# A change to a kernel

A Trainium2 kernel in Tile. Each change is traced through the code before it is run; then its result is given, and at the end why.

## The inputs

From the reference program:

~~~python
kernel_name = 'mk_seq_postln_d1_jaxref_r4_66ff6c'
~~~

The reference program's inputs, by name, type and shape:

~~~text
L0_attn_hidden_states: float32 [1, 2048, 512]
L0_attn_w_qa: float32 [384, 512]
L0_attn_q_a_ln_w: float32 [384]
L0_attn_w_qb: float32 [3072, 384]
L0_attn_w_kva: float32 [192, 512]
L0_attn_kv_a_ln_w: float32 [128]
L0_attn_w_kvb: float32 [4096, 128]
L0_attn_w_o: float32 [512, 2048]
L0_ffn_weight: float32 [512, 512]
L0_ffn_scale_weight: float32 [512]
L0_ffn_bias: float32 [512]
~~~

## The kernel

This version passes the check below. Parts that the changes do not touch are left out, as marked.

~~~python
import math
from contextlib import ExitStack
import concourse.bass as bass
import concourse.tile as tile
from concourse import mybir
from concourse._compat import with_exitstack
from concourse.masks import make_identity
F16 = mybir.dt.float16
BF16 = mybir.dt.bfloat16
F32 = mybir.dt.float32
F32R = mybir.dt.float32r
AF = mybir.ActivationFunctionType
ALU = mybir.AluOpType
AX = mybir.AxisListType
PSUM = bass.MemoryType.PSUM
DRAM = bass.MemoryType.DRAM
P = 128
S = 2048
HID = 512
H = 16
LT = 3
KT = 4
NB = 4
QB = 512
NPAIR = H // 2
SM_SCALE = 192 ** -0.5
V_UP = 1024.0
P_UP = 16384.0
NEG = -1.0e30
def chunks(nk):
    if nk <= 512:
        return [[(0, max(nk, 256))]]
    if nk <= 1024:
        return [[(0, nk // 2), (nk // 2, nk // 2)]]
    if nk == 1152:
        return [[(0, 384), (384, 384)], [(768, 384)]]
    r = nk - 1024
    if r <= 512:
        return [[(0, 512), (512, 512)], [(1024, r)]]
    return [[(0, 512), (512, 512)], [(1024, r // 2), (1024 + r // 2, r // 2)]]
@with_exitstack
def mla_block(ctx: ExitStack, tc: tile.TileContext, a, out):
    nc = tc.nc
    ET = mybir.EngineType
    dram = ctx.enter_context(tc.tile_pool(name="dram", bufs=1, space=DRAM))
    const = ctx.enter_context(tc.tile_pool(name="const", bufs=1))
    small = ctx.enter_context(tc.tile_pool(name="small", bufs=6))
    def move(queue, dst, src):
        queue.dma_start(dst.bitcast(F32), src.bitcast(F32))
    def split(ps, h, l, scale=None):
        if scale is None:
            nc.scalar.activation(h, ps, AF.Copy)
            nc.vector.tensor_tensor(l, ps, h.bitcast(F32), ALU.subtract)
        else:
            nc.scalar.activation(h, ps, AF.Copy, scale=scale)
            nc.vector.scalar_tensor_tensor(l, ps, scale, h.bitcast(F32), ALU.mult, ALU.subtract)
    cq_d = [dram.tile([P, 2, LT, QB], F32R, name=f"cq_d{b}") for b in range(NB)]
    wq_d = [dram.tile([P, 2, LT, 512], F32R, name=f"wq_d{g}") for g in range(4)]
    wpe_d = [dram.tile([P, 2, LT, 256], F32R, name=f"wpe_d{g}") for g in range(4)]
    ot_d = [[dram.tile([P, 4, 256], F32, name=f"ot_d{b}_{p}") for p in range(NPAIR)] for b in range(NB)]
    ident = const.tile([P, P], F32, name="ident")
    make_identity(nc, ident)
    identb = const.tile([P, P], BF16, name="identb")
    nc.vector.tensor_copy(identb, ident)
    maskb = const.tile([P, P], BF16, name="maskb")
    nc.gpsimd.dma_start(maskb, a["mask"])
    ones = const.tile([P, 1], F32, name="ones")
    nhalf = const.tile([P, 4], F32, name="nhalf")
    nc.vector.memset(nhalf, -0.5)
    nc.scalar.activation(ones, nhalf[:, 0:1], AF.Copy, scale=-2.0)
    qln = const.tile([P, LT], F32, name="qln")
    nc.scalar.dma_start(qln, a["qln"])
    kvln = const.tile([P, 1], F32, name="kvln")
    nc.scalar.dma_start(kvln, a["kvln"])
    kvln_o = const.tile([P, 1], F32, name="kvln_o")
    nc.vector.tensor_scalar_mul(kvln_o, kvln, 1.0 / (V_UP * P_UP))
    rq = const.tile([P, S // P], F32, name="rq")
    ctx_kv = ctx.enter_context(ExitStack())
    ctx.enter_context(tc.tile_pool(name="pad_l", bufs=1)).tile([P, 8], F32, name="pad_l")
    kv = ctx_kv.enter_context(tc.tile_pool(name="kv", bufs=1))
    Kn = kv.tile([P, 2, S], F32R, name="Kn")
    Kp = kv.tile([P, 2, S], F32R, name="Kp")
    V = [kv.tile([P, 2, 4, P], F16, name=f"V{b}") for b in range(NB)]
    with tc.tile_pool(name="ps_w", bufs=1, space=PSUM) as ps_w:
        ramp = V[3][:, 0].rearrange("p t d -> p (t d)")
        nc.vector.memset(ramp, 0.0)
        idle = ps_w.tile([P, 512], F32, name="idle")
        for _ in range(10):
            nc.tensor.matmul(idle, ramp[:, :P], ramp, start=True, stop=True)
    ctx.enter_context(tc.tile_pool(name="pad_r", bufs=1, side="right")).tile([P, 8], F32, name="pad_r")
    blk = ctx.enter_context(tc.tile_pool(name="blk", bufs=2, side="right"))
    ctx_p = ctx.enter_context(ExitStack())
    prj = ctx_p.enter_context(tc.tile_pool(name="prj", bufs=1, side="right"))
    psum = {}
    ctx_a = ctx.enter_context(ExitStack())
    psum["m"] = ctx_a.enter_context(tc.tile_pool(name="ps_m0", bufs=4, space=PSUM, side="right"))
    psum["s"] = ctx_a.enter_context(tc.tile_pool(name="ps_s0", bufs=2, space=PSUM))
    blk0 = ctx_a.enter_context(tc.tile_pool(name="blk0", bufs=1))
    pa = ctx_a.enter_context(tc.tile_pool(name="pa", bufs=1))
    pa2 = ctx_a.enter_context(tc.tile_pool(name="pa2", bufs=2))
    def split_tile(raw, n, name, step):
        h = pa.tile([P, KT, n], F32R, name=f"{name}_h")
        l = pa.tile([P, KT, n], F32R, name=f"{name}_l")
        for i in range(0, KT, step):
            split(raw[:, i : i + step], h[:, i : i + step], l[:, i : i + step])
        return h, l
    A, B, C, D = (K[:, :, c : c + 512] for c in (1536, 1024) for K in (Kn, Kp))
# ... lines 108 to 112 left out
    def weights_q(g, direct=None):
        if direct is None:
            wk = pa.tile([P, 4, P], F32, tag="wk", name=f"wk{g}")
# ... lines 116 to 118 left out
        for lt in range(LT):
            sc = qln[:, lt : lt + 1]
            if direct is None:
                raw = pa2.tile([P, 256], F32, tag="wraw", name=f"rpe{g}_{lt}", bufs=4)
# ... lines 123 to 129 left out
            else:
                to = pa2.tile([P, 2, 256], F32R, tag="st", name=f"wpst{g}_{lt}", bufs=3)
            split(raw, to[:, 0], to[:, 1], sc)
            move(nc.sync, wpe_d[g][:, :, lt], to)
        for lt in range(LT):
            sc = qln[:, lt : lt + 1]
            if direct is None:
                raw = pa2.tile([P, 4, P], F32, tag="wraw", name=f"wqb{g}_{lt}", bufs=4)
# ... lines 138 to 140 left out
            ps = psum["m"].tile([P, 512], F32, tag="m", name=f"ps_wq{g}_{lt}")
# ... lines 142 to 147 left out
            else:
                to = direct[0][:, :, lt]
                st = pa2.tile([P, 2, 256], F32R, tag="st", name=f"wst{g}_{lt}", bufs=3)
# ... lines 151 to 155 left out
    def value_output(p, pool, tag):
        wvo = state["wvo"][p]
        for j in range(2):
            ps = pool.tile([P, HID], F32, tag=tag, name=f"ps_wo{2 * p + j}")
            nc.tensor.matmul(ps, state["wv"][:, 2 * p + j], state["wo"][2 * p + j], start=True, stop=True)
            split(ps, wvo[:, 0, j, :], wvo[:, 1, j, :], kvln_o)
            yield
    def value_outputs(pairs, pool, tags):
        todo = [(p, j, tag) for p, tag in zip(pairs, tags) for j in range(2)]
        tiles = [pool.tile([P, HID], F32, tag=tag, name=f"ps_wo{2 * p + j}") for p, j, tag in todo]
        for (p, j, tag), ps in zip(todo, tiles):
            nc.tensor.matmul(ps, state["wv"][:, 2 * p + j], state["wo"][2 * p + j], start=True, stop=True)
        for (p, j, tag), ps in zip(todo, tiles):
            split(ps, state["wvo"][p][:, 0, j, :], state["wvo"][p][:, 1, j, :], kvln_o)
    def rsqrt(dst, ms, n, eps):
        t = small.tile([P, 4], F32, tag="rs", name="rs_t")
        nc.gpsimd.tensor_scalar_add(t[:, :n], ms, eps)
        nc.gpsimd.tensor_tensor(dst, t[:, :n], nhalf[:, :n], ALU.pow)
    def project_x(hb, wkv, wqa, direct=None, raws=None):
        b, o = hb // 2, (hb % 2) * 256
        half = slice(o, o + 256)
        xh = pa2.tile([P, KT, 256], F32R, tag="xh", name=f"xh{hb}")
        xl = pa2.tile([P, KT, 256], F32R, tag="xl", name=f"xl{hb}")
        for kt in range(0, KT, 2):
            if raws is None:
                xr = pa2.tile([P, 2, 256], F32, tag="wraw", name=f"xr{hb}_{kt}", bufs=4)
# ... lines 182 to 185 left out
        csk = pa.tile([P, 2, 2, 64], F32, tag="csk", name=f"csk{hb}")
# ... lines 187 to 189 left out
        for i in range(2):
            ps = psum["m"].tile([P, 512], F32, tag="m", name=f"ps_kv{hb}_{i}")
# ... lines 192 to 197 left out
            junk = pa2.tile([P, P], F32, tag="junk", name="junk")
            ms = small.tile([P, 1], F32, tag="ms", name="ms")
            nc.scalar.activation(junk, ps[:, :P], AF.Square, scale=P ** -0.5, accum_out=ms)
            rot = pa2.tile([P, 2, 64], F32, tag="rot", name="rot")
# ... lines 202 to 204 left out
            rk = small.tile([P, 2], F32, tag="rk", name="rk")
            rsqrt(rk[:, 0:1], ms, 1, 1e-6)
            nk = pa2.tile([P, P], F32, tag="nk", name="nk")
            nc.vector.tensor_scalar(nk, ps[:, :P], rk[:, 0:1], None, ALU.mult)
            kp = pa2.tile([P, 2, 64], F32, tag="kp", name="kp")
# ... lines 210 to 219 left out
        acc = pa2.tile([P, 256], F32, tag="acc", name=f"acc{hb}")
        for lt in range(LT):
            ps = psum["m"].tile([P, 512], F32, tag="m", name=f"ps_cq{hb}_{lt}")
# ... lines 223 to 229 left out
            if direct is None:
                st = pa2.tile([P, 2, 256], F32R, tag="st", name=f"cqst{hb}_{lt}", bufs=3)
                split(ps[:, :256], st[:, 0], st[:, 1])
                move(nc.sync, cq_d[b][:, :, lt, half], st)
            else:
                split(ps[:, :256], direct[:, 0, lt, half], direct[:, 1, lt, half])
            sq = pa2.tile([P, 256], F32, tag="sq", bufs=1, name=f"sq{hb}_{lt}") if lt else acc
            nc.scalar.activation(sq, ps[:, :256], AF.Square, scale=(LT * P) ** -0.5)
            if lt:
                nc.vector.tensor_tensor(acc, acc, sq, ALU.add)
            if lt == 1:
                pt = psum["m"].tile([P, 2, 2, P], F32, tag="m", name=f"ps_kt{hb}")
                for i, (nk, kp) in enumerate(flip):
                    nc.tensor.transpose(pt[:, 0, i, :], nk, ident)
                    nc.tensor.transpose(pt[:, 1, i, :], kp.rearrange("p a d -> p (a d)"), ident)
                cols = slice(hb * 256, (hb + 1) * 256)
                for k_, K in ((0, Kn), (1, Kp)):
                    split(pt[:, k_].rearrange("p a c -> p (a c)"), K[:, 0, cols], K[:, 1, cols])
            yield
        norms.append((hb, acc))
    norms = []
    def query_norms():
        while norms:
            hb, acc = norms.pop()
            ps = psum["m"].tile([P, 512], F32, tag="m", name=f"ps_rq{hb}")
            for t in range(2):
                nc.tensor.matmul(ps[:, t : t + 1], acc[:, t * P : (t + 1) * P], ones, start=True, stop=True)
            msq = small.tile([P, 2], F32, tag="msq", name="msq")
            nc.vector.tensor_copy(msq, ps[:, :2])
            rc = rq[:, 2 * hb : 2 * hb + 2]
            rsqrt(rc, msq, 2, 1e-6)
            nc.gpsimd.tensor_scalar_mul(rc, rc, SM_SCALE)
    state = {"queue": nc.gpsimd}
    later = []
    def put_off(dst, src, n=0):
        if state["queue"] is nc.gpsimd:
            nc.gpsimd.dma_start(dst, src)
        else:
            later.append([n, dst, src])
    def put_in(all=False):
        kept = []
        for n, dst, src in later:
            if n == 0 or all:
                nc.sync.dma_start(dst, src)
            else:
                kept.append([n - 1, dst, src])
        later[:] = kept
    def load_block(b):
        if b == NB:
            return
        cq = prj.tile([P, 2, LT, QB], F32R, tag="cq", name=f"cq{b}")
        if b:
            move(state["queue"], cq, cq_d[b])
        cs = prj.tile([P, 2, QB], F32, tag="cs", name=f"cs{b}")
        (state["queue"] if b else nc.sync).dma_start(cs, a["csq"][b])
        state["cq"], state["cs"] = cq, cs
    def load_wq(b, p):
        if b == NB:
            return
        w = state["wq", b, p] = prj.tile([P, 2, LT, 256], F32R, tag="wq", name=f"wq{b}_{p}")
        c0 = (p % 2) * 256
        move(state["queue"], w, wq_d[p // 2][:, :, :, c0 : c0 + 256])
    def load_wpe(b, g):
        if b == NB:
            return
        w = state["wpe", b, g] = prj.tile([P, 2, LT, 256], F32R, tag="wpe", name=f"wpe{b}_{g}")
        move(state["queue"], w, wpe_d[g])
    def project_pe(b, g, direct=None):
        if direct is None and ("wpe", b, g) not in state:
# ... lines 299 to 301 left out
        prod = prj.tile([P, 2, 2, QB], F32, tag="prod", name=f"prod{b}_{g}")
        for x in range(2):
            ps = psum["m"].tile([P, QB], F32, tag="m", name=f"ps_pe{b}_{g}_{x}")
# ... lines 305 to 321 left out
        ph = prj.tile([P, 2, QB], F32R, tag="ph", name=f"ph{b}_{g}")
        nc.scalar.activation(ph, rp, AF.Copy)
        pe = blk.tile([P, 4, QB], F32R, tag="pe", name=f"pe{b}_{g}")
# ... lines 325 to 338 left out
    def project_nope(b, p, direct=None):
# ... lines 340 to 343 left out
        qn = blk.tile([P, 2, 2, QB], F32R, tag="qn", name=f"qn{b}_{p}")
        for j in range(2):
            ps = psum["m"].tile([P, QB], F32, tag="m", name=f"ps_qn{b}_{p}_{j}")
            n = 0
            for lt in range(LT):
                for i, k in ((0, 0), (0, 1), (1, 0)):
# ... lines 350 to 352 left out
                    n += 1
            split(ps, qn[:, 0, j, :], qn[:, 1, j, :], kvln)
            if j == 1:
                state["qn", b, p] = qn
                if b or p == NPAIR - 1:
                    load_wq(*((b, p + 1) if p + 1 < NPAIR else (b + 1, 0)))
                if p == NPAIR - 1:
                    load_block(b + 1)
            yield
    def project(b, p):
        if p % 2 == 0:
            yield from project_pe(b, p // 2)
        yield from project_nope(b, p)
    def score(ps, c0, w, b, p, j, qt, masked):
        qs = slice(qt * P, (qt + 1) * P)
        qn = state["qn", b, p]
        pe = state["pe", b, p // 2]
        qh, ql = qn[:, 0, j, qs], qn[:, 1, j, qs]
        qp = pe[:, 2 * (p % 2) + j, qs]
        by_product = masked is not None
        ops = [(qh, Kn, 0), (qh, Kn, 1), (ql, Kn, 0), (qp, Kp, 0), (qp, Kp, 1)]
        for n, (lhs, K, i) in enumerate(ops):
            nc.tensor.matmul(ps[:, :w], lhs, K[:, i, c0 : c0 + w], start=n == 0, stop=n == 4 and not by_product)
        def mask():
            nc.tensor.matmul(ps[:, masked : masked + P], identb, maskb, start=False, stop=True)
        if by_product:
            if b == 0:
                return mask
            mask()
    def head_scores(pools, b, p, j, qt, nk, prev):
        t = 4 * b + qt
        r = rq[:, t : t + 1]
        cks = chunks(nk)
        nt = len(cks)
        neg = small.tile([P, 2], F32, tag="neg", name="neg")
        tiles = []
        for ti, ck in enumerate(cks):
            if b == 2 and ti == 1:
                ps = psum["t"].tile([P, 1, 512], F32, tag="t", name=f"s{b}_{p}_{qt}_{j}_{ti}", bufs=2)
            else:
                k = "s"
                if b == 3:
                    state["turn"] = (state.get("turn", -1) + 1) % 3
                    k = "ssu"[state["turn"]]
                ps = psum[k].tile(
                    [P, 2, 512], F32, tag=k, name=f"s{b}_{p}_{qt}_{j}_{ti}", bufs=3 if b == 1 else 1 if k == "u" else 2
                )
            w = ck[0][1]
            for ci, (c0, w) in enumerate(ck):
                d = nk - P - c0
                score(ps[:, ci, :], c0, w, b, p, j, qt, d if 0 <= d < w else None)
            v = ps[:, : len(ck), :w]
            if ti == nt - 1 == 0:
                next(prev, None)
            nc.vector.tensor_reduce(neg[:, ti : ti + 1], v, axis=AX.XY, op=ALU.max, negate=True)
            tiles.append((v, ck[0][0], len(ck), w))
            if ti < nt - 1:
                next(prev, None)
                next(prev, None)
        bias = small.tile([P, 1], F32, tag="bias", name="bias")
        if nt == 1:
            nc.vector.tensor_scalar(bias, neg[:, 0:1], r, None, ALU.mult)
        else:
            nc.vector.tensor_scalar(bias, neg[:, 0:1], neg[:, 1:2], r, ALU.min, ALU.mult)
        for _ in prev:
            pass
        pr = pools[1].tile([P, nk], F32, tag="pr", name=f"pr{b}_{p}_{qt}_{j}", bufs=(5, 3, 2)[b - 1])
        sums = small.tile([P, 2], F32, tag="sums", name="sums")
        for ti, (v, c0, n, w) in enumerate(tiles):
            nc.scalar.activation(
                pr[:, c0 : c0 + n * w].rearrange("p (a c) -> p a c", a=n),
                v,
                AF.Exp,
                bias=bias,
                scale=r,
                accum_out=sums[:, ti : ti + 1],
            )
        inv = small.tile([P, 1], F32, tag="inv", name="inv")
        if nt == 1:
            nc.vector.tensor_scalar(inv, sums[:, 0:1], 1.0 / P_UP, None, ALU.mult)
        else:
            nc.vector.tensor_scalar(inv, sums[:, 0:1], sums[:, 1:2], 1.0 / P_UP, ALU.add, ALU.mult)
        nc.vector.reciprocal(inv, inv)
        return pr, inv
    def turn(words, sq, dst):
        nc.vector.transpose(
            sq.rearrange("p (k c r) -> p c k r", k=4, r=32), words.rearrange("p (c k r) -> p c k r", k=4, r=32)
        )
        nc.sync.dma_start(dst, sq.rearrange("p (k x) -> p k x", k=4))
    def gather(PT, src):
        for k in range(4):
            nc.sync.dma_start(
                PT[32 * k : 32 * k + 32].bitcast(F32).rearrange("p (q x) -> p q x", q=4),
                src[:, k].rearrange("(q p) x -> p q x", q=4),
            )
    def head_probs(pools, b, p, j, qt, nk, PT, pr, inv):
        words = pools[0].tile([P, nk], F32, tag="hl", name=f"hl{b}_{p}_{qt}_{j}", bufs=(4, 3, 2)[b - 1])
        hl = words.bitcast(F16).rearrange("p (n a) -> p a n", a=2)
        step = nk if nk <= 1024 else nk // 2
        cuts = [slice(c, c + step) for c in range(0, nk, step)]
        for c in cuts:
            nc.scalar.activation(hl[:, 0, c], pr[:, c], AF.Copy, scale=inv)
        yield
        for c in cuts:
            nc.vector.scalar_tensor_tensor(hl[:, 1, c], pr[:, c], inv, hl[:, 0, c], ALU.mult, ALU.subtract)
            if c != cuts[-1]:
                yield
        if j == 0:
            state["sq"] = dram.tile([P, 4, nk // 2], F32, tag=f"sq{b}", name=f"sq{b}_{p}_{qt}", bufs=4)
        sq = state["sq"]
        turn(words, pr, sq[:, :, j * nk // 4 : (j + 1) * nk // 4])
        if j == 1:
            gather(PT, sq)
        put_in()
    def pair_scores(pool, b, p, qt, nk):
        t = 4 * b + qt
        r = rq[:, t : t + 1]
        w = max(nk, 256)
        ps = psum["s"].tile([P, 2, 512], F32, tag="s", name=f"s{b}_{p}_{qt}")
        for mask in [score(ps[:, j, :], 0, w, b, p, j, qt, nk - P) for j in range(2)]:
            mask()
        neg = small.tile([P, 2], F32, tag="neg", name="neg")
        nc.vector.tensor_reduce(neg, ps[:, :, :nk], axis=AX.X, op=ALU.max, negate=True)
        bias = small.tile([P, 2], F32, tag="bias", name="bias")
        nc.vector.tensor_scalar(bias, neg, r, None, ALU.mult)
        pr = pool.tile([P, 2, nk], F32, tag=f"pr{qt}", name=f"pr{b}_{p}_{qt}")
        sums = small.tile([P, 2], F32, tag="sums", name="sums")
        for j in range(2):
            nc.scalar.activation(
                pr[:, j, :], ps[:, j, :nk], AF.Exp, bias=bias[:, j : j + 1], scale=r, accum_out=sums[:, j : j + 1]
            )
        inv = small.tile([P, 2], F32, tag="inv", name="inv")
        nc.vector.tensor_scalar(inv, sums, 1.0 / P_UP, None, ALU.mult)
        nc.vector.reciprocal(inv, inv)
        return pr, inv
    def pair_probs(pool, b, p, qt, nk, PT, pr, inv):
        words = pool.tile([P, 2 * nk], F32, tag=f"hl{qt}", name=f"hl{b}_{p}_{qt}")
        hl = words.bitcast(F16).rearrange("p (j n a) -> p j a n", j=2, a=2)
        for j in range(2):
            iv = inv[:, j : j + 1]
            nc.scalar.activation(hl[:, j, 0, :], pr[:, j, :], AF.Copy, scale=iv)
            nc.vector.scalar_tensor_tensor(hl[:, j, 1, :], pr[:, j, :], iv, hl[:, j, 0, :], ALU.mult, ALU.subtract)
        sq = dram.tile([P, 4, nk // 2], F32, tag="sq0", name=f"sq{b}_{p}_{qt}", bufs=4)
        turn(words, pr.rearrange("p j n -> p (j n)"), sq)
        gather(PT[:, : 4 * nk], sq)
        yield
    def values(b, p, qt, nk, PT):
        kts = nk // P
        v = PT[:, : 4 * nk].rearrange("p (q j k r a) -> p j a k q r", j=2, q=4, a=2, k=kts)
        ps = psum["m"].tile([P, 512], F32, tag="m", name=f"o{b}_{p}_{qt}")
        n = 0
        for k in range(kts):
            if k == kts // 2:
                yield
            vt = V[k // 4]
            for i, l in ((0, 0), (0, 1), (1, 0)):
                nc.tensor.matmul(
                    ps[:, :256], vt[:, i, k % 4, :], v[:, :, l, k, :], start=n == 0, stop=n == 3 * kts - 1
                )
                n += 1
        ot = blk.tile([P, 256], F32, tag="ot", name=f"ot{b}_{p}_{qt}")
        nc.scalar.activation(ot, ps[:, :256], AF.Copy)
        put_off(ot_d[b][p][:, qt, :], ot)
        yield
    fillers = []
    def fill(n=1):
        while n > 0 and fillers:
            try:
                next(fillers[0])
                n -= 1
            except StopIteration:
                fillers.pop(0)
    def drain():
        while fillers:
            fill()
    wkv_r = blk.tile([P, KT, 256], F32, tag="pe", name="wkv_r")
    wqa_r = blk.tile([P, KT, LT * P], F32, tag="pe", name="wqa_r")
    x_r = [blk.tile([P, KT, 256], F32, tag="qn", name=f"x_r{hb}") for hb in range(2)]
    wqb_r = prj.tile([P, LT, 4, P], F32, tag="prod", name="wqb_r")
    wpe_r = prj.tile([P, LT, 256], F32, tag="ph", name="wpe_r")
    wk0 = pa.tile([P, 4, P], F32, tag="wk", name="wk0")
# ... lines 534 to 543 left out
    wpe0 = prj.tile([P, 2, LT, 256], F32R, tag="wpe", name="wpe0_0")
    wq0 = prj.tile([P, 2, LT, 256], F32R, tag="wq", name="wq0_0")
# ... lines 546 to 548 left out
        for _ in project_x(hb, wkv, wqa, state["cq"], x_r[hb]):
            pass
    for _ in weights_q(0, (wq0, wpe0, wk0, wqb_r, wpe_r)):
        pass
    query_norms()
    for _ in project_nope(0, 0, wq0):
        pass
    for _ in project_pe(0, 0, wpe0):
        pass
    for _ in weights_q(1):
        pass
    def rest_of_x():
        for i in range(2, 8):
            yield from project_x(i, wkv, wqa)
        query_norms()
    def rest_of_w():
        for g in range(2, 4):
            yield from weights_q(g)
    side = [rest_of_x(), rest_of_w()]
    probs, vals = [], []
    def flush():
        while probs:
            for _ in probs.pop():
                pass
    def units(pool, ring, b):
        lag = min(ring.shape[1] // (2048 * (b + 1)) - 1, 3) if b else 2
        for p in range(NPAIR):
            put_in(True)
            if p + 1 == NPAIR:
                at = (1, 2, 4, 5) if b < NB - 1 else (1, 3, 5, 7)
            elif p % 2 == 0 and p + 2 < NPAIR:
                at = (0, 1, 2, 3) if (b, p) == (1, 0) else (0, 1, 3, 4)
            else:
                at = (3, 4)
            if b and p % 2 == 0 and p + 2 < NPAIR:
                fillers.append(project_pe(b, p // 2 + 1))
            if p + 1 < NPAIR:
                fillers.append(project(b, p + 1) if b == 0 else project_nope(b, p + 1))
            elif b + 1 < NB:
                fillers.append(project(b + 1, 0))
            if b == NB - 1 and p == NPAIR - 1:
                ctx_p.close()
                pcr = state["pcr"] = ctx.enter_context(
                    tc.tile_pool(name="pcr", bufs=2, side="right", reuse_waits="tile")
                )
                state["wvo"] = [pcr.tile([P, 2, 2, HID], F32R, name=f"wvo{p}", bufs=1) for p in range(EARLY)]
                for i in range(EARLY):
                    fillers.append(value_output(i, psum["m"], "m"))
                at = (3, 4, 5, 6)
            for qt in range(4):
                nk = (4 * b + qt + 1) * P
                if (b, p, qt) == (NB - 1, 0, 1):
                    ctx_f.enter_context(tc.manual_schedule(engines={ET.PE, ET.SP, ET.DVE, ET.Activation}))
                if (b, p, qt) == (0, NPAIR - 1, 3):
                    s0, PT = -4 * nk, prj.tile([P, 4 * nk], F16, tag="ph", name="carry")
                elif b == 0:
                    s0, PT = -4 * nk, pool.tile([P, 4 * nk], F16, tag=f"PT{qt}", name=f"PT{p}_{qt}")
                else:
                    s0 = room(2048 * (b + 1), ring.shape[1], 4 * nk, (b, p) == (2, NPAIR - 1) and qt > 0)
                    PT = ring[:, s0 : s0 + 4 * nk]
                vg = values(b, p, qt, nk, PT)
                if nk <= 512:
                    pi = pair_scores(pool, b, p, qt, nk)
                    flush()
                    probs.append(pair_probs(pool, b, p, qt, nk, PT, *pi))
                    fill()
                    next(side[0], None)
                    if p and qt % 2:
                        next(side[1], None)
                    if qt % 2:
                        next(side[0], None)
                    run_values(lag)
                    run_values(lag)
                else:
                    for j in range(2):
                        prepare_output(b, p, 2 * qt + j)
                        prev = probs.pop() if probs else iter(())
                        pi = head_scores(pool, b, p, j, qt, nk, prev)
                        probs.append(head_probs(pool, b, p, j, qt, nk, PT, *pi))
                        if (b, p, qt, j) == (1, 0, 1, 0):
# ... lines 629 to 632 left out
                        run_values(lag)
                vals.append([vg, 0, s0, s0 + 4 * nk])
# ... lines 635 to 637 left out
    def half_values():
        next(vals[0][0])
        vals[0][1] += 1
        if vals[0][1] == 2:
            vals.pop(0)
    def run_values(depth):
        for _ in range(1 + len(vals) - depth):
            half_values()
    def room(n, size, need, dense):
        while True:
            slots = [(c, n) for c in range(0, size - n + 1, n)]
            gaps = [(c, need) for c in sorted([0] + [v[3] for v in vals]) if c + need <= size]
            for c, w in gaps + slots if dense else slots + gaps:
                if all(c + w <= v[2] or c >= v[3] for v in vals):
                    return c
            if len(vals) == 1:
                flush()
            half_values()
    EARLY = 2
    ohl = []
    def latent_load(b, p, by=nc.sync.dma_start):
        o = state["o", b, p] = state["pcr"].tile([P, 4, 256], F32, tag="o", name=f"o{b}_{p}")
        by(o, ot_d[b][p])
    def latent_split(b, p):
        if b == NB - 1 and p >= 4:
            oh, ol = ohl[p - 4]
        else:
            oh = state["pcr"].tile([P, 4, 256], F32R, tag="oh", name=f"oh{b}_{p}")
            ol = state["pcr"].tile([P, 4, 256], F32R, tag="ol", name=f"ol{b}_{p}")
        split(state.pop(("o", b, p)), oh, ol)
        return oh, ol
    def latent(b, p):
        latent_load(b, p)
        return latent_split(b, p)
    cuts = {}
    def load_wo(g, pool, tag):
        w = pool.tile([P, 4, HID], F32, tag=tag, name=f"wo{g}", bufs=1 if tag == "wo" else 2)
        nc.sync.dma_start(w, a["wo"][:, 4 * g : 4 * g + 4])
        state.setdefault("wo", []).extend(w[:, j] for j in range(4))
    def prepare_output(b, p, k):
        if b < NB - 1:
            return
        if (p, k) == (NPAIR - 2, 2):
            state["wv"] = blk.tile([P, H, P], F32, tag="pe", name="wv")
            nc.sync.dma_start(state["wv"], a["wv"])
        if p == NPAIR - 1:
            if k == 1:
                load_wo(0, blk, "qn")
            if k in (2, 3):
                latent_load(0, k - 2)
            if k == 4:
                load_wo(1, state["pcr"], "wo")
            if k in (5, 6):
                cuts[0, k - 5] = latent_split(0, k - 5)
            if k == 7:
                latent_load(0, EARLY, put_off)
    def accumulate(acc, p, t, oh, ol):
        for j in range(2):
            c = slice(j * P, (j + 1) * P)
            for n, (l, i) in enumerate(((oh, 0), (oh, 1), (ol, 0))):
                nc.tensor.matmul(
                    acc,
                    l[:, t, c],
                    state["wvo"][p][:, i, j, :],
                    start=p == 0 and j == 0 and n == 0,
                    stop=p == NPAIR - 1 and j == 1 and n == 2,
                )
    units(blk0, None, 0)
    for g in side:
        for _ in g:
# ... lines 708 to 713 left out
    psum["m"] = ctx_m.enter_context(tc.tile_pool(name="ps_m", bufs=2, space=PSUM, side="right", reuse_waits="tile"))
    ring = ctx_m.enter_context(tc.tile_pool(name="rings", bufs=1, reuse_waits="tile")).tile(
# ... lines 716 to 719 left out
    with tc.manual_schedule(engines={ET.PE, ET.SP}), ExitStack() as ctx_f:
        for b in range(1, NB):
            with ExitStack() as ctx_s:
                for k in ("s", "ts", "us")[b - 1]:
                    psum[k] = ctx_s.enter_context(
                        tc.tile_pool(name=f"ps_{k}{b}", bufs=1, space=PSUM, reuse_waits="tile")
                    )
                pools = [
                    ctx_s.enter_context(tc.tile_pool(name=f"{k}{b}", bufs=2, reuse_waits="tile")) for k in ("hl", "pr")
                ]
                units(pools, ring, b)
        ps_a = ctx.enter_context(tc.tile_pool(name="ps_a", bufs=4, space=PSUM, reuse_waits="tile"))
        accs = [ps_a.tile([P, HID], F32, tag="acc", name=f"acc0_{t}") for t in range(4)]
        pcq = ctx.enter_context(tc.tile_pool(name="pcq", bufs=1, side="right", reuse_waits="tile"))
        wvo = state["wvo"]
        wvo += [pcq.tile([P, 2, 2, HID], F32R, name=f"wvo{EARLY + i}") for i in range(2)]
        load_wo(2, blk, "pe")
        latent_load(0, EARLY + 1)
        load_wo(3, blk, "qn")
        for p in range(EARLY):
            vo = value_output(EARLY + p, psum["m"], "m")
            for t in range(4):
                if p and len(vals) > 1:
                    half_values()
                accumulate(accs[t], p, t, *cuts[0, p])
                if t in (1, 2):
                    next(vo)
            cuts[0, EARLY + p] = latent_split(0, EARLY + p)
        while vals:
            half_values()
        put_in(True)
    state["queue"] = nc.gpsimd
    ctx_m.close()
    ctx_kv.close()
    ps_f = ctx.enter_context(tc.tile_pool(name="ps_f", bufs=2, space=PSUM, reuse_waits="tile"))
    pc = ctx.enter_context(tc.tile_pool(name="pc", bufs=1, reuse_waits="tile"))
    wvo += [pc.tile([P, 2, 2, HID], F32R, name=f"wvo{p}") for p in range(EARLY + 2, NPAIR - 1)]
    wvo.append(state["pcr"].tile([P, 2, 2, HID], F32R, tag="wo", name="wvo7", bufs=1))
    fsc = pc.tile([P, HID], F32, name="fsc")
    nc.gpsimd.dma_start(fsc, a["fsc"].partition_broadcast(P))
    fb = pc.tile([P, HID], F32, name="fb")
    nc.gpsimd.dma_start(fb, a["fb"].partition_broadcast(P))
    fw = pc.tile([P, 2, KT, HID], F32R, name="fw")
    ohl[:] = [[pc.tile([P, 4, 256], F32R, name=f"ohl{p}_{i}") for i in range(2)] for p in range(4)]
    def load_fw(kt):
        raw = pc.tile([P, HID], F32, tag="xb", name=f"fraw{kt}", bufs=2)
        nc.scalar.dma_start(raw, a["fw"][:, kt])
        nc.vector.tensor_tensor(raw, raw, fsc, ALU.mult)
        dg = raw[:, kt * P : (kt + 1) * P]
        nc.vector.tensor_tensor(dg, dg, ident, ALU.add)
        split(raw, fw[:, 0, kt, :], fw[:, 1, kt, :])
    def layer_norm(dst, src, parts=1):
        st = small.tile([P, 6], F32, tag="bn", name="bn")
        nc.vector.bn_stats(st, src)
        mv = small.tile([P, 2], F32, tag="mv", name="mv")
        nc.vector.bn_aggr(mv, st)
        r = small.tile([P, 1], F32, tag="lnr", name="lnr")
        t = small.tile([P, 1], F32, tag="lnt", name="lnt")
        nc.vector.tensor_scalar(t, mv[:, 1:2], 1e-5, None, ALU.add)
        nc.gpsimd.tensor_tensor(r, t, nhalf[:, :1], ALU.pow)
        for i in range(parts):
            c = slice(i * HID // parts, (i + 1) * HID // parts)
            nc.vector.tensor_scalar(dst[:, c], src[:, c], mv[:, 0:1], r, ALU.subtract, ALU.mult)
    def residual(b, t, acc):
        x = pc.tile([P, HID], F32, tag="x", name=f"x{b}_{t}", bufs=4)
        nc.sync.dma_start(x, a["x"][4 * b + t])
        nc.vector.tensor_tensor(x, acc, x, ALU.add)
        return x
    def first_norm(b, t, x):
        x1 = pc.tile([P, HID], F32, tag="x1", name=f"x1_{b}_{t}", bufs=4)
        layer_norm(x1, x)
        return x1
    def ffn(t, x1):
        pt = ps_f.tile([P, KT, P], F32, tag="tp", name=f"tp{t}")
        for kt in range(KT):
            nc.tensor.transpose(pt[:, kt, :], x1[:, kt * P : (kt + 1) * P], ident)
        xt = pc.tile([P, 2, KT, P], F32R, tag="xt", name=f"xt{t}", bufs=2)
        split(pt, xt[:, 0], xt[:, 1])
        xb = pc.tile([P, HID], F32, tag="xb", name=f"xb{t}", bufs=2)
        yield 1
        ps = ps_f.tile([P, HID], F32, tag="ff", name=f"ff{t}")
# ... lines 801 to 818 left out
    def advance(n=1):
        for _ in range(n):
            if late and next(late[0], None) is None:
                late.pop(0)
    CUT = 2
    with tc.manual_schedule(engines={ET.PE}):
        order = [(b, p) for b in range(NB) for p in range(NPAIR)]
        for b in range(NB):
            last = b == NB - 1
            if b == 1:
                fbr = blk.tile([1, 2, HID], F32R, tag="pe", name="fbr")
                split(fb[0:1, :], fbr[:, 0, :], fbr[:, 1, :])
                one = blk.tile([1, P], F32R, tag="pe", name="one")
                nc.scalar.activation(one, ident[0:1, :], AF.Copy, bias=1.0, scale=0.0)
                state["fb"] = one, fbr
            if b:
                accs = [ps_a.tile([P, HID], F32, tag="acc", name=f"acc{b}_{t}") for t in range(4)]
# ... lines 836 to 861 left out
def _layout(i):
# ... lines 863 to 892 left out
    csq = np.stack([np.tile(cos.T, (4, 1)), np.tile(sin.T, (4, 1))], 1)
# ... lines 894 to 898 left out
def kernel(**inputs):
# ... lines 900 to 903 left out
    args = {
        k: nc.dram_tensor(f"in_{k}_dram", v.shape, mybir.dt.from_np(v.dtype), kind="ExternalInput").ap()
        for k, v in arrays.items()
    }
    out = nc.dram_tensor("out_0_dram", (1, S, HID), F32, kind="ExternalOutput").ap()
# ... lines 909 to 913 left out
~~~

## The check

Each version is built for the chip and then run in the instruction-level simulator with its race detector on. The run must end, and the outputs must be finite and agree with the reference within bounds. A version can fail by a data race, a semaphore race, a deadlock, NaN or inf, wrong values, a read of memory that it has not written, or a refusal by the build. The simulator fills memory that was never written with NaN and refuses most reads of bytes that still belong to an earlier tile. Tile gives a tile its slot at its first write; tiles of one tag take their slots in the order in which the code first writes them, while other ready work may be reordered; a deadlock over slots is found when the kernel is built.

## Change 1, to the kernel above

~~~diff
--- before.py
+++ after.py
@@ -58,6 +58,7 @@
     wq_d = [dram.tile([P, 2, LT, 512], F32R, name=f"wq_d{g}") for g in range(4)]
     wpe_d = [dram.tile([P, 2, LT, 256], F32R, name=f"wpe_d{g}") for g in range(4)]
     ot_d = [[dram.tile([P, 4, 256], F32, name=f"ot_d{b}_{p}") for p in range(NPAIR)] for b in range(NB)]
+    inv_d = [[dram.tile([8, P], F32, name=f"inv_d{b}_{p}") for p in range(NPAIR)] for b in range(NB)]
     ident = const.tile([P, P], F32, name="ident")
     make_identity(nc, ident)
     identb = const.tile([P, P], BF16, name="identb")
@@ -259,8 +260,9 @@
             rc = rq[:, 2 * hb : 2 * hb + 2]
             rsqrt(rc, msq, 2, 1e-6)
             nc.gpsimd.tensor_scalar_mul(rc, rc, SM_SCALE)
-    state = {"queue": nc.gpsimd}
+    state = {"queue": nc.gpsimd, "pc": None}
     later = []
+    due = []
     def put_off(dst, src, n=0):
         if state["queue"] is nc.gpsimd:
             nc.gpsimd.dma_start(dst, src)
@@ -379,6 +381,23 @@
             if b == 0:
                 return mask
             mask()
+    def sums_of(b, p):
+        if ("sums", b, p) not in state:
+            state["sums", b, p] = small.tile([P, 2 if b > 1 else 1, 8], F32, tag="sums", name=f"sums{b}_{p}", bufs=2)
+            due.append((b, p))
+        return state["sums", b, p]
+    def settle():
+        while due:
+            b, p = due.pop(0)
+            sums = state.pop(("sums", b, p))
+            inv = small.tile([P, 8], F32, tag="inv", name=f"inv{b}_{p}", bufs=2)
+            if b > 1:
+                nc.vector.tensor_tensor(inv, sums[:, 0], sums[:, 1], ALU.add)
+                nc.vector.reciprocal(inv, inv)
+            else:
+                nc.vector.reciprocal(inv, sums[:, 0])
+            with nc.allow_non_contiguous_dma(reason="one word of each query"):
+                nc.gpsimd.dma_start(inv_d[b][p].rearrange("t q -> q t"), inv)
     def head_scores(pools, b, p, j, qt, nk, prev):
         t = 4 * b + qt
         r = rq[:, t : t + 1]
@@ -416,53 +435,41 @@
             nc.vector.tensor_scalar(bias, neg[:, 0:1], neg[:, 1:2], r, ALU.min, ALU.mult)
         for _ in prev:
             pass
-        pr = pools[1].tile([P, nk], F32, tag="pr", name=f"pr{b}_{p}_{qt}_{j}", bufs=(5, 3, 2)[b - 1])
-        sums = small.tile([P, 2], F32, tag="sums", name="sums")
+        parts = []
         for ti, (v, c0, n, w) in enumerate(tiles):
+            pr = pools[1].tile([P, n * w], F32, tag="pr", name=f"pr{b}_{p}_{qt}_{j}_{ti}", bufs=(5, 6, 5)[b - 1])
             nc.scalar.activation(
-                pr[:, c0 : c0 + n * w].rearrange("p (a c) -> p a c", a=n),
+                pr.rearrange("p (a c) -> p a c", a=n),
                 v,
                 AF.Exp,
                 bias=bias,
                 scale=r,
-                accum_out=sums[:, ti : ti + 1],
+                accum_out=sums_of(b, p)[:, ti, 2 * qt + j : 2 * qt + j + 1],
             )
-        inv = small.tile([P, 1], F32, tag="inv", name="inv")
-        if nt == 1:
-            nc.vector.tensor_scalar(inv, sums[:, 0:1], 1.0 / P_UP, None, ALU.mult)
-        else:
-            nc.vector.tensor_scalar(inv, sums[:, 0:1], sums[:, 1:2], 1.0 / P_UP, ALU.add, ALU.mult)
-        nc.vector.reciprocal(inv, inv)
-        return pr, inv
-    def turn(words, sq, dst):
+            parts.append((pr, c0))
+        return parts
+    def turn(PT, x0, words, sq):
         nc.vector.transpose(
             sq.rearrange("p (k c r) -> p c k r", k=4, r=32), words.rearrange("p (c k r) -> p c k r", k=4, r=32)
         )
-        nc.sync.dma_start(dst, sq.rearrange("p (k x) -> p k x", k=4))
-    def gather(PT, src):
+        n = sq.shape[1] // 4
         for k in range(4):
-            nc.sync.dma_start(
-                PT[32 * k : 32 * k + 32].bitcast(F32).rearrange("p (q x) -> p q x", q=4),
-                src[:, k].rearrange("(q p) x -> p q x", q=4),
-            )
-    def head_probs(pools, b, p, j, qt, nk, PT, pr, inv):
-        words = pools[0].tile([P, nk], F32, tag="hl", name=f"hl{b}_{p}_{qt}_{j}", bufs=(4, 3, 2)[b - 1])
-        hl = words.bitcast(F16).rearrange("p (n a) -> p a n", a=2)
-        step = nk if nk <= 1024 else nk // 2
-        cuts = [slice(c, c + step) for c in range(0, nk, step)]
-        for c in cuts:
-            nc.scalar.activation(hl[:, 0, c], pr[:, c], AF.Copy, scale=inv)
+            to = PT[32 * k : 32 * k + 32].bitcast(F32).rearrange("p (q x) -> p q x", q=4)
+            nc.sync.dma_start(to[:, :, x0 : x0 + n], sq.rearrange("(q p) (k x) -> k p q x", q=4, k=4)[k])
+    def head_probs(pools, b, j, nk, PT, parts):
+        cut = []
+        for pr, c0 in parts:
+            words = pools[0].tile([P, pr.shape[1]], F32, tag="hl", name=f"hl{pr.name}", bufs=(4, 3, 3)[b - 1])
+            cut.append((pr, c0, words, words.bitcast(F16).rearrange("p (n a) -> p a n", a=2)))
+        for pr, c0, words, hl in cut:
+            nc.scalar.activation(hl[:, 0], pr, AF.Copy, scale=P_UP)
         yield
-        for c in cuts:
-            nc.vector.scalar_tensor_tensor(hl[:, 1, c], pr[:, c], inv, hl[:, 0, c], ALU.mult, ALU.subtract)
-            if c != cuts[-1]:
+        for n, (pr, c0, words, hl) in enumerate(cut):
+            nc.vector.scalar_tensor_tensor(hl[:, 1], pr, P_UP, hl[:, 0], ALU.mult, ALU.subtract)
+            if n + 1 < len(cut):
                 yield
-        if j == 0:
-            state["sq"] = dram.tile([P, 4, nk // 2], F32, tag=f"sq{b}", name=f"sq{b}_{p}_{qt}", bufs=4)
-        sq = state["sq"]
-        turn(words, pr, sq[:, :, j * nk // 4 : (j + 1) * nk // 4])
-        if j == 1:
-            gather(PT, sq)
+        for pr, c0, words, hl in cut:
+            turn(PT(), (j * nk + c0) // 4, words, pr)
         put_in()
     def pair_scores(pool, b, p, qt, nk):
         t = 4 * b + qt
@@ -476,29 +483,29 @@
         bias = small.tile([P, 2], F32, tag="bias", name="bias")
         nc.vector.tensor_scalar(bias, neg, r, None, ALU.mult)
         pr = pool.tile([P, 2, nk], F32, tag=f"pr{qt}", name=f"pr{b}_{p}_{qt}")
-        sums = small.tile([P, 2], F32, tag="sums", name="sums")
         for j in range(2):
             nc.scalar.activation(
-                pr[:, j, :], ps[:, j, :nk], AF.Exp, bias=bias[:, j : j + 1], scale=r, accum_out=sums[:, j : j + 1]
+                pr[:, j, :],
+                ps[:, j, :nk],
+                AF.Exp,
+                bias=bias[:, j : j + 1],
+                scale=r,
+                accum_out=sums_of(b, p)[:, 0, 2 * qt + j : 2 * qt + j + 1],
             )
-        inv = small.tile([P, 2], F32, tag="inv", name="inv")
-        nc.vector.tensor_scalar(inv, sums, 1.0 / P_UP, None, ALU.mult)
-        nc.vector.reciprocal(inv, inv)
-        return pr, inv
-    def pair_probs(pool, b, p, qt, nk, PT, pr, inv):
+        return pr
+    def pair_probs(pool, b, p, qt, nk, PT, pr):
         words = pool.tile([P, 2 * nk], F32, tag=f"hl{qt}", name=f"hl{b}_{p}_{qt}")
         hl = words.bitcast(F16).rearrange("p (j n a) -> p j a n", j=2, a=2)
         for j in range(2):
-            iv = inv[:, j : j + 1]
-            nc.scalar.activation(hl[:, j, 0, :], pr[:, j, :], AF.Copy, scale=iv)
-            nc.vector.scalar_tensor_tensor(hl[:, j, 1, :], pr[:, j, :], iv, hl[:, j, 0, :], ALU.mult, ALU.subtract)
-        sq = dram.tile([P, 4, nk // 2], F32, tag="sq0", name=f"sq{b}_{p}_{qt}", bufs=4)
-        turn(words, pr.rearrange("p j n -> p (j n)"), sq)
-        gather(PT[:, : 4 * nk], sq)
+            nc.scalar.activation(hl[:, j, 0, :], pr[:, j, :], AF.Copy, scale=P_UP)
+            nc.vector.scalar_tensor_tensor(
+                hl[:, j, 1, :], pr[:, j, :], P_UP, hl[:, j, 0, :], ALU.mult, ALU.subtract
+            )
+        turn(PT[:, : 4 * nk], 0, words, pr.rearrange("p j n -> p (j n)"))
         yield
     def values(b, p, qt, nk, PT):
         kts = nk // P
-        v = PT[:, : 4 * nk].rearrange("p (q j k r a) -> p j a k q r", j=2, q=4, a=2, k=kts)
+        v = (PT() if b else PT)[:, : 4 * nk].rearrange("p (q j k r a) -> p j a k q r", j=2, q=4, a=2, k=kts)
         ps = psum["m"].tile([P, 512], F32, tag="m", name=f"o{b}_{p}_{qt}")
         n = 0
         for k in range(kts):
@@ -604,13 +611,13 @@
                 elif b == 0:
                     s0, PT = -4 * nk, pool.tile([P, 4 * nk], F16, tag=f"PT{qt}", name=f"PT{p}_{qt}")
                 else:
-                    s0 = room(2048 * (b + 1), ring.shape[1], 4 * nk, (b, p) == (2, NPAIR - 1) and qt > 0)
-                    PT = ring[:, s0 : s0 + 4 * nk]
-                vg = values(b, p, qt, nk, PT)
+                    s0, PT = None, place(ring, 2048 * (b + 1), 4 * nk, (b, p) == (2, NPAIR - 1) and qt > 0)
                 if nk <= 512:
                     pi = pair_scores(pool, b, p, qt, nk)
                     flush()
-                    probs.append(pair_probs(pool, b, p, qt, nk, PT, *pi))
+                    probs.append(pair_probs(pool, b, p, qt, nk, PT, pi))
+                    if qt == 1:
+                        settle()
                     fill()
                     next(side[0], None)
                     if p and qt % 2:
@@ -621,25 +628,43 @@
                     run_values(lag)
                 else:
                     for j in range(2):
+                        if 2 * qt + j == 1:
+                            settle()
                         prepare_output(b, p, 2 * qt + j)
                         prev = probs.pop() if probs else iter(())
                         pi = head_scores(pool, b, p, j, qt, nk, prev)
-                        probs.append(head_probs(pool, b, p, j, qt, nk, PT, *pi))
+                        probs.append(head_probs(pool, b, j, nk, PT, pi))
                         if (b, p, qt, j) == (1, 0, 1, 0):
                             half_values()
                             half_values()
                         if 2 * qt + j in at:
                             fill()
-                        run_values(lag)
-                vals.append([vg, 0, s0, s0 + 4 * nk])
+                        run_values(lag + (b == 3 and j == 0))
+                if b:
+                    tile_ = PT.entry
+                    tile_[0] = values(b, p, qt, nk, PT)
+                    vals.append(tile_)
+                else:
+                    vals.append([values(b, p, qt, nk, PT), 0, s0, s0 + 4 * nk])
             drain()
         if b:
             flush()
+        if b == NB - 1:
+            settle()
     def half_values():
         next(vals[0][0])
         vals[0][1] += 1
         if vals[0][1] == 2:
             vals.pop(0)
+    def place(ring, n, need, dense):
+        entry = [None, 0, None, None]
+        def get():
+            if entry[2] is None:
+                s0 = room(n, ring.shape[1], need, dense)
+                entry[2:] = [s0, s0 + need]
+            return ring[:, entry[2] : entry[3]]
+        get.entry = entry
+        return get
     def run_values(depth):
         for _ in range(1 + len(vals) - depth):
             half_values()
@@ -656,15 +681,25 @@
     EARLY = 2
     ohl = []
     def latent_load(b, p, by=nc.sync.dma_start):
-        o = state["o", b, p] = state["pcr"].tile([P, 4, 256], F32, tag="o", name=f"o{b}_{p}")
+        o = state["pcr"].tile([P, 4, 256], F32, tag="o", name=f"o{b}_{p}")
         by(o, ot_d[b][p])
+        n, pool = (4, state["pcr"]) if state["pc"] is None else (1, state["pc"])
+        src = inv_d[b][p].rearrange("(n t) q -> n (t q)", n=n)
+        iv = [pool.tile([P, 1024 // n], F32, tag="iv", name=f"iv{b}_{p}_{i}", bufs=2) for i in range(n)]
+        for i in range(n):
+            by(iv[i], src[i].partition_broadcast(P))
+        state["o", b, p] = o, iv
     def latent_split(b, p):
         if b == NB - 1 and p >= 4:
             oh, ol = ohl[p - 4]
         else:
             oh = state["pcr"].tile([P, 4, 256], F32R, tag="oh", name=f"oh{b}_{p}")
             ol = state["pcr"].tile([P, 4, 256], F32R, tag="ol", name=f"ol{b}_{p}")
-        split(state.pop(("o", b, p)), oh, ol)
+        o, iv = state.pop(("o", b, p))
+        parts = o.rearrange("p t q -> p (t q)").rearrange("p (n x) -> p n x", n=len(iv))
+        for i, v in enumerate(iv):
+            nc.gpsimd.tensor_tensor(parts[:, i], parts[:, i], v, ALU.mult)
+        split(o, oh, ol)
         return oh, ol
     def latent(b, p):
         latent_load(b, p)
@@ -752,7 +787,7 @@
     ctx_m.close()
     ctx_kv.close()
     ps_f = ctx.enter_context(tc.tile_pool(name="ps_f", bufs=2, space=PSUM, reuse_waits="tile"))
-    pc = ctx.enter_context(tc.tile_pool(name="pc", bufs=1, reuse_waits="tile"))
+    pc = state["pc"] = ctx.enter_context(tc.tile_pool(name="pc", bufs=1, reuse_waits="tile"))
     wvo += [pc.tile([P, 2, 2, HID], F32R, name=f"wvo{p}") for p in range(EARLY + 2, NPAIR - 1)]
     wvo.append(state["pcr"].tile([P, 2, 2, HID], F32R, tag="wo", name="wvo7", bufs=1))
     fsc = pc.tile([P, HID], F32, name="fsc")
~~~

### Trace

1. The diff, hunk by hunk.
 - `inv_d`: 32 DRAM tiles of [8, P].
 - `state` gains "pc"; a `due` list is added.
 - `sums_of` and `settle`: tags "sums" and "inv" of `small`, now bufs=2, with a gpsimd DMA into `inv_d`.
 - `head_scores`: one `pr` tile per chunk (bufs 5, 6, 5), with the accumulator output going to a column of the shared sums tile.
 - `turn`/`gather`/`head_probs`: the DRAM bounce `sq` goes, and four SBUF to SBUF DMAs per turn replace it. `hl` bufs become 4, 3, 3.
 - `pair_scores`/`pair_probs`: scale P_UP instead of `inv`.
 - `values`, `place`, `vals`: the ring slot is picked lazily.
 - `units`: `settle()` calls and a new `run_values` depth.
 - `latent_load`/`latent_split`: tag "iv" in `pcr` or `pc`, and a gpsimd multiply.
 - `state["pc"]` is set.

2. Sums columns. Block 0 and block 1 (nk 640 to 1024) have one tile per head, so shape [P, 1, 8] fits. Block 2 at nk=1152 gives `[[(0, 384), (384, 384)], [(768, 384)]]`, and at 1536 it gives r=512, so two tiles. Block 3 has r from 640 to 1024, again two tiles. Over four qt and two j, columns 0..7 would all be written if the tile lived through the pair. `accum_out` to a one-column slice is legal.

3. Does the tile live through the pair? `sums_of` runs `due.append((b, p))` when the tile is created, so at the pair's first head.
 - Block 0, p=0: qt=0 writes columns 0 and 1, and due=[(0,0)]. qt=1 writes columns 2 and 3 in `pair_scores`. Then `if qt == 1: settle()` runs.
 - `settle` is `while due`, with no test for a complete pair. It pops (0,0), and `nc.vector.reciprocal(inv, sums[:, 0])` reads columns 0..7. Columns 4..7 have no writer.
 - qt=2 finds the key popped, makes a second tile and appends (0,0) again. qt=2 and 3 write columns 4..7 there.
 - At p=1, qt=1, `due` is [(0,0), (0,1)]. The second (0,0) tile is read with columns 0..3 unwritten in it, and its DMA overwrites all of `inv_d[0][0]`.
 - In a middle trip, b=2, p=3, settle before head 1 takes the current pair with column 0 alone written. Both rows of the other columns are unwritten in `tensor_tensor(inv, sums[:, 0], sums[:, 1], ALU.add)`.
 The suspicion holds. On the first trip the bytes are fresh ones of `small`, so the simulator has NaN there. This happens on every schedule, if the kernel reaches the simulator.

4. Operands of `settle`. The reciprocal and add are SBUF to SBUF, F32. The DMA moves 1024 single words under `allow_non_contiguous_dma`, the source partition is dim 0, and nothing is cast. The DMA is legal; it is merely slow.

5. The direct turn. For k=0..3 the destination is `PT[32k:32k+32]` viewed as p q x, with partition in dim 0. The source is `sq.rearrange("(q p) (k x) -> k p q x", q=4, k=4)[k]`, where partition = 32q+p. The SBUF source therefore has p in dim 0 with step one partition, and q as a later dim stepping 32 partitions. The Trainium skill's DMA page warns that an SBUF-side pattern whose non-leading dim steps whole partitions builds and mis-addresses on the chip, the later step being applied inside the partition's row. In the removed code this reorder read `src` from DRAM, where it was harmless. Whether the simulator models the chip or flat indexing is not shown, but this is a second fault for the hardware.

6. Offsets of the turn. x0 = (j·nk + c0)/4 words. For nk=1152, j=1, c0=768, x0=480 and n=96, ending at 576 = 2·1152/4. The bounds hold. The k-major slices of each chunk, n = w·chunks/4, tile the range in the order `values` expects. No gap there.

7. Lazy ring slot. `place.get` calls `room` at the first `PT()`, inside the resumed `head_probs`. The entry joins `vals` only after both heads of qt. Head 0's probs are drained in head 1's `head_scores`, so `entry[2]` is set while the entry is not yet in `vals`. Could `room` hand the same range to another tile meanwhile? The next `PT()` belongs to the next qt, whose entry is asked for only after `vals.append(tile_)`. Could `vals` hold an entry with None bounds when `room` compares? Every entry is placed by its own head 0, drained before the append. Closed for bounds. For b=0 entries `s0=-4*nk`, and these compare as before.

8. SBUF in the score phases. Block 2: pr 6·4096 + hl 3·4096 = 36864, against 3·6144·2 = 36864 before. Block 3: 5·4096 + 3·4096 = 32768, against 2·8192·2 = 32768. Equal in both. Block 3's last pair adds 2·1024 for "iv" in `pcr`; the ring's size is on left-out lines, so that total cannot be formed.

9. SBUF in the last phase, after `ctx_m.close()`, `ctx_kv.close()` and the earlier `ctx_p.close()`. Bytes per partition:
 - `blk`: pe 2·8192, qn 2·8192, ot 2·1024 = 34816.
 - `pcr`: wvo0, wvo1 16384; o 8192; oh 8192; ol 8192; wo 8192; iv 2·1024 = 2048. Sum 51200.
 - `pcq`: 2·8192 = 16384.
 - `pc`: wvo4..6 24576; fsc 2048; fb 2048; fw 16384; ohl 8·4096 = 32768; xb 4096; x 8192; x1 8192; xt 8192; iv with n=1 is 1024 words, 2·4096 = 8192. Sum 114688.
 Total 34816 + 51200 + 16384 + 114688 = 217088.
 The Trainium skill gives 224 KiB active and about 208 KiB usable, 212992 bytes, once the DMA descriptor scratch is taken off. That is over by 4096 before `const` and `small` are added. Before the change the same sum is 217088 − 10240 = 206848. `const` adds about 1.3 KiB (ident 512, identb 256, maskb 256, small ones) and `small` about 2.3 KiB (twelve tags of six 32-byte slots). That gives near 210.5 thousand bytes, which fits.

10. Are these pools really open together? `blk`, `pcr`, `pcq` and `pc` are all entered on `ctx` and none is closed before the end. Both "iv" uses are real: `pcr`'s copy is made by `latent_load(0, 0)` while `state["pc"]` is None, and `pc`'s by later pairs. Left-out parts (some of `ffn`, the final loop) can only add tags. The sum stands unless the builder leaves more than 208 KiB.

11. `latent_split` on gpsimd: `parts[:, i]` [P, 256] times `iv` is SBUF only and legal. For `latent_load(0, EARLY, put_off)` the loads queue in `later` and `put_in` issues them; the names match.

12. Ranking. The unwritten columns of step 3 are certain but appear only when the kernel runs. The source pattern of step 5 also needs a run. The SBUF overflow of step 9 is met while the kernel is built, before either. Its one doubt is the exact usable size; with more room, the first symptom would be the read of unwritten sums, as NaN or an unwritten-read report. The forecast is a build refusal for space.

Verdict before the run: the build refuses it (chance of passing: 3 in 100).

### Result

The version was refused by the build.

~~~text
ValueError: Not enough space for pool "pc" with 112 kb per partition, max_allocated=0 in MemoryType.SB. There was 104.5 kb per partition left
  Pool allocated at kernel.py:790
  line 945, in kernel: mla_block(tc, args, out)
~~~

## Trying a fix

Step 9 found it. Pool `pc` asks for its 112 kb, of which `iv` with n=1 takes 8; 104.5 kb are left, and 104 suffice without it. Quarter-size `iv` tiles stay in `pcr`, already paid for. Step 3's early settlement, hidden behind the refusal, is mended too.

~~~diff
--- before.py
+++ after.py
@@ -387,6 +387,6 @@
             due.append((b, p))
         return state["sums", b, p]
-    def settle():
-        while due:
+    def settle(keep=1):
+        while len(due) > keep:
             b, p = due.pop(0)
             sums = state.pop(("sums", b, p))
@@ -651,5 +651,5 @@
             flush()
         if b == NB - 1:
-            settle()
+            settle(0)
     def half_values():
         next(vals[0][0])
@@ -684,5 +684,5 @@
         o = state["pcr"].tile([P, 4, 256], F32, tag="o", name=f"o{b}_{p}")
         by(o, ot_d[b][p])
-        n, pool = (4, state["pcr"]) if state["pc"] is None else (1, state["pc"])
+        n, pool = 4, state["pcr"]
         src = inv_d[b][p].rearrange("(n t) q -> n (t q)", n=n)
         iv = [pool.tile([P, 1024 // n], F32, tag="iv", name=f"iv{b}_{p}_{i}", bufs=2) for i in range(n)]
~~~

The pool then needs 104 of 104.5 kb. Four `iv` tiles share two slots, so later loads wait for multiplies on GpSimd, which are free to run early; no cycle shows. Keeping one entry in `due` leaves the open pair's sums alone, and the last call takes that pair. The main risk is step 5's source pattern, whose later dimension steps 32 partitions: a simulator that follows the chip would give wrong values. Chance of passing: 62 in 100.

The patched version was refused by the build.

~~~text
ValueError: I-767: the build refuses the DMA traced at kernel.py:458. Dim 1 of its source access pattern on pr0_0_0_709, [[256, 32], [8192, 4], [1, 64]] ([step, count] in elements), steps 32 partitions, but only dim 0's step may select partitions of SB. Step partitions in dim 0 only: reorder the other side of the copy instead, or issue one DMA for each step of dim 1.
  line 946, in kernel: r = run_bass_kernel_spmd(nc, [{f"in_{k}_dram": v for k, v in arrays.items()}], core_ids=[0])
~~~

### A second try, on top of the first

The run shows the first fault gone: `pc` now fits, and a fault it hid appears, the one step 5 names. For `pr0_0_0` a row holds 2·128 = 256 words, so `[256, 32]` steps one partition, `[8192, 4]` steps 32·256 words, or 32 partitions, and `[1, 64]` is one k slice. `sq.rearrange("(q p) (k x) -> k p q x", q=4, k=4)[k]` in `turn` brings it about; the change took this reorder from the DRAM side to SBUF. Reordering the other side cannot help, since `PT` is in SBUF too and puts the four q in its free dimension. So each q needs its own DMA: 32 source partitions onto 32 of `PT`. The DRAM bounce would also do, but would undo the change. `head_probs` and `pair_probs` share `turn`, so one repair serves both.

~~~diff
--- before.py
+++ after.py
@@ -456,5 +456,6 @@
         for k in range(4):
             to = PT[32 * k : 32 * k + 32].bitcast(F32).rearrange("p (q x) -> p q x", q=4)
-            nc.sync.dma_start(to[:, :, x0 : x0 + n], sq.rearrange("(q p) (k x) -> k p q x", q=4, k=4)[k])
+            for q in range(4):
+                nc.sync.dma_start(to[:, q, x0 : x0 + n], sq[32 * q : 32 * q + 32, k * n : (k + 1) * n])
     def head_probs(pools, b, j, nk, PT, parts):
         cut = []
~~~

Each source is now 32 partitions in dim 0 and n contiguous words, and the same bytes reach the same places: row 32q+p, slice k, to partition 32k+p, slot q. The count rises from 4 to 16 DMAs per turn, all on the Sync queue, which the manual schedule keeps in traced order. What remains is a deadlock over slots or a fault that only the simulator shows, as neither has been reached yet. Chance of passing: 66 in 100.

The patched version passed the check.

The run confirms the two refusals cured: the freed bytes in `pc`, and DMAs that select partitions in dim 0 only. The patched version was not run on a chip. `keep` was not tested alone. The patch gives up the full-row `iv` loads and holds two quarters at a time; `state["pc"]` is now unused. "Keeps in traced order" is false for block 0: `units(blk0, None, 0)` precedes `manual_schedule`. "Neither has been reached yet" is unsupported for the slots: the second refusal came at line 946, after `mla_block` at line 945 had returned, and whether the slots had been given out by then rests on left-out lines.

## Why change 1 failed

The builder's messages give both rules: a pool must fit in the bytes left when it is opened, and on the SBUF side of a DMA only dim 0 may select partitions.

Before the change `pc` held 106496 bytes, 512 fewer than the changed version left, and the q step lay in a DRAM source, where no partition is selected. Of the about 208 KiB that the Trainium skill calls usable, the 107008 left and the 102400 in the other large open pools leave about 3,500 for the small ones, near step 9's estimate for `const` and `small`.

On a chip. The build refuses this version, so no program exists and nothing reaches a chip.

The trace in hindsight. Step 9 decided the first refusal, and its doubt about usable size, shared by steps 10 and 12, is settled. Step 12 is wrong that the source pattern of step 5 needs a run: the build refuses it, though only after the space fault is gone. So with more room the first symptom would have been that refusal, not the read of unwritten sums that step 12 names. Step 11 gives `parts[:, i]` as [P, 256], which holds only for n=4; with n=1 it is [P, 1024], still SBUF only and legal. Step 8 left the ring's total open, and the message names only `pc`. Step 3's early settlement reached no run: the patched version keeps the open pair in `due`.

To carry over. When a change adds a tile tag to a pool opened late beside others that are still open, add up every open pool in bytes with the new tag times its bufs; here 8192 bytes met 512 spare. When a copy's DRAM side becomes SBUF, check again that dim 0 alone selects partitions.
